# A change to a kernel

A Trainium2 kernel in raw Bass. Each change is traced through the code before it is run; then its result is given, and at the end why.

## The inputs

The reference program's inputs, by name, type and shape:

~~~text
x: float32 [4, 256, 128]
ctx_1024: float32 [4, 64, 128]
mask_BxSxS2_ik0: int32 [4, 256, 64]
mask_SxS2_fk0: float32 [256, 64]
L0_xattn_W_kv: float32 [128, 256]
L0_xattn_b_kv: float32 [256]
L0_xattn_W_q: float32 [128, 128]
L0_xattn_b_q: float32 [128]
L0_xattn_W_o: float32 [128, 128]
L0_xattn_b_o: float32 [128]
L0_ffn_centroids: float32 [16, 128]
L0_ffn_expert_biases: float32 [16]
L0_ffn_Wr: float32 [16, 128, 128]
L0_ffn_br: float32 [16, 128]
L0_ffn_Ws: float32 [2, 128, 128]
L0_ffn_bs: float32 [2, 128]
L1_xattn_ln_gamma: float32 [128]
L1_xattn_ln_beta: float32 [128]
L1_xattn_w_q: float32 [128, 1024]
L1_xattn_w_kv: float32 [128, 2048]
L1_xattn_w_out: float32 [1024, 128]
L1_xattn_b_out: float32 [128]
L1_xattn_gate: float32 [1]
L1_ffn_gate_w: float32 [128, 32]
L1_ffn_shared_gate_w: float32 [128, 256]
L1_ffn_shared_up_w: float32 [128, 256]
L1_ffn_shared_down_w: float32 [256, 128]
L1_ffn_routed_gate_w: float32 [32, 128, 256]
L1_ffn_routed_up_w: float32 [32, 128, 256]
L1_ffn_routed_down_w: float32 [32, 256, 128]
L2_xattn_wq: float32 [128, 128]
L2_xattn_bq: float32 [128]
L2_xattn_wk: float32 [128, 128]
L2_xattn_bk: float32 [128]
L2_xattn_wv: float32 [128, 128]
L2_xattn_bv: float32 [128]
L2_xattn_wo: float32 [128, 128]
L2_xattn_bo: float32 [128]
L2_ffn_g1: float32 [128]
L2_ffn_g2: float32 [128]
L2_ffn_Wq: float32 [128, 128]
L2_ffn_Wkc: float32 [32, 128]
L2_ffn_Wvc: float32 [32, 128]
L2_ffn_Wo: float32 [128, 128]
L2_ffn_Wr: float32 [8, 128]
L2_ffn_expert_bias: float32 [8]
L2_ffn_sW1: float32 [128, 128]
L2_ffn_sW2: float32 [128, 128]
L2_ffn_sW3: float32 [128, 128]
L2_ffn_eW1: float32 [8, 128, 128]
L2_ffn_eW2: float32 [8, 128, 128]
L2_ffn_eW3: float32 [8, 128, 128]
L3_xattn_Wq: float32 [128, 128]
L3_xattn_Wkv: float32 [256, 128]
L3_xattn_Wout: float32 [128, 128]
L3_ffn_centroids: float32 [8, 128]
L3_ffn_ln_g: float32 [8, 128]
L3_ffn_ln_b: float32 [8, 128]
L3_ffn_w1: float32 [8, 128, 512]
L3_ffn_b1: float32 [8, 512]
L3_ffn_w2: float32 [8, 512, 128]
L3_ffn_b2: float32 [8, 128]
~~~

## The kernel

This version passes the check below. Parts that the changes do not touch are left out, as marked.

~~~python
from contextlib import ExitStack
import numpy as np
import concourse.bass as bass
from concourse import mybir
F32 = mybir.dt.float32
BF16 = mybir.dt.bfloat16
I32 = mybir.dt.int32
U32 = mybir.dt.uint32
ALU = mybir.AluOpType
ACT = mybir.ActivationFunctionType
X = mybir.AxisListType.X
P = 128
B, S, D = 4, 256, 128
# ... lines 14 to 16 left out
BANK = 512
# ... lines 18 to 21 left out
STACK = PAIR * len(Q_PARTS)
E5, E6 = 1e-5, 1e-6
LN = (1.0, E5)
LN_LN = (1.0 + E5, E5 * E5)
LN_RMS = (1.0 + E6, E6 * E5)
CONSTS = [("ident", 128), ("count_ge", 128), ("ones", 128), ("headmask16", 16), ("headmask4", 4), ("headmask2", 2), ("pairmask", 2), ("sumrow", 128),
          ("cosq", 256), ("sinq", 256), ("rot", 128), ("expdesc", 32), ("token_at", 8), ("tile_end", 7),
          ("expert_at", 32), ("step_at", 40), ("neghalf", 8)]
PATTERNS = [("i64rep", 512), ("neghead16", 1024), ("neghead4", 1024), ("neghead8", 512)]
L0A = [("a0wk", 128), ("a0wv", 128), ("a0wq", 128), ("a0wo", 256), ("a0bv", 128), ("a0bo", 128),
       ("a0bk", 1), ("a0bq", 1)]
L0F = [("f0wr", 2048), ("f0ws", 256), ("f0cent", 16), ("f0eb", 16), ("f0br", 128)]
L1A = [("a1wk", 1024), ("a1wv", 1024), ("a1wq", 1024), ("a1wo", 1024), ("a1bo", 128), ("a1g", 1),
       ("a1b", 1), ("a1gate", 1)]
L1S = [("f1gw", 32), ("f1sgu", 512), ("f1sd", 256)]
L2A = [("a2wk", 128), ("a2wv", 128), ("a2wq", 128), ("a2wo", 256), ("a2bv", 128), ("a2bo", 128),
       ("a2bk", 1), ("a2bq", 1)]
L2F = [("f2g1", 1), ("f2g2", 1), ("f2wq", 128), ("f2wkc", 128), ("f2wvc", 32), ("f2wo", 128), ("f2wr", 8),
       ("f2eb", 8), ("f2w1", 1152), ("f2w3", 1152), ("f2w2", 1152)]
L3A = [("a3wk", 128), ("a3wv", 128), ("a3wq", 128), ("a3wo", 256), ("f3cent", 8), ("f3g", 8), ("f3b", 8),
       ("f3b1", 32), ("f3b2", 1024)]
L1M = 32 * 768
L3M = 8 * 1024
EARLY = 28 * 768
WORK = 11264
GROUPS = [("consts", CONSTS), ("patterns", PATTERNS), ("l0a", L0A), ("l0f", L0F), ("l1a", L1A), ("l1s", L1S),
          ("l2a", L2A), ("l2f", L2F), ("l3a", L3A)]
def words(group):
    return sum(n for _, n in group)
class Signal:
    def __init__(self, handle):
        self.handle, self.done = handle, 0
class Program:
    def __init__(self, nc, ctx, dram):
        self.nc, self.ctx, self.dram, self.signals = nc, ctx, dram, {}
        def sb(name, n, dt=F32):
            return ctx.enter_context(nc.sbuf_tensor(name, [P, n], dt))
        self.sb = sb
        self.c = {}
        self.loads = []
        self.work = sb("work", WORK)
        self.wmoe = sb("wmoe", L1M)
        late = L3M
        for name, group in GROUPS:
            if name == "patterns":
                t = self.work[:, 0:words(group)]
            elif name == "l0f":
                t = self.wmoe[:, EARLY:EARLY + words(group)]
            elif name in ("l2a", "l2f", "l3a"):
                t = self.wmoe[:, late:late + words(group)]
                late += words(group)
            else:
                t = sb(name, words(group))[:, :]
            at = 0
            for part, n in group:
                self.c[part] = t[:, at:at + n]
                at += n
            self.loads.append((name, t))
        self.xl = self.wmoe[:, late:late + 1024]
        self.x = sb("x", 1024)
        self.xn = sb("xn", 1024)
        self.xnT = sb("xnT", 1024)
        self.ctxn = sb("ctxn", 256)
        self.ctxT = sb("ctxT", 512)
        self.small = sb("small", 2048)
        self.maskT0 = self.work[:, 4096:5120].bitcast(I32)
        self.maskT3 = self.work[:, 5120:5376]
        self.mb = sb("mb", 1024, BF16)
        self.mb3 = sb("mb3", 768, BF16)
        self.i64 = sb("i64", 512, BF16)
        self.i64big = sb("i64big", 512, BF16)
        self.nh = {16: sb("nh16", 1024, BF16), 4: sb("nh4", 1024, BF16), 8: sb("nh8", 512, BF16)}
        self.identb = sb("identb", 128, BF16)
        self.ps = ctx.enter_context(nc.psum_tensor("ps", [P, 8, BANK], F32))
        self.load_sem = {}
        for name in ["x", "ctx", "mask"] + [n for n, _ in self.loads] + ["moe1", "moe1b", "moe3"]:
            self.load_sem[name] = ctx.enter_context(nc.semaphore(f"loaded_{name}"))
    def sig(self, name):
        if name not in self.signals:
            self.signals[name] = Signal(self.ctx.enter_context(self.nc.semaphore(name)))
# ... lines 102 to 107 stand in the diff
        def _(sp):
            order = dict(k.loads)
            sp.dma_start(order["consts"], k.dram["consts"]).then_inc(k.load_sem["consts"], 16)
            sp.dma_start(order["patterns"], k.dram["patterns"]).then_inc(k.load_sem["patterns"], 16)
            sp.dma_start(k.x[:, :], k.dram["x"]).then_inc(k.load_sem["x"], 16)
            sp.dma_start(k.ctxn[:, :], k.dram["ctx"]).then_inc(k.load_sem["ctx"], 16)
            sp.dma_start(order["l0a"], k.dram["l0a"]).then_inc(k.load_sem["l0a"], 16)
            sp.dma_start(k.maskT0[0:SC, :], k.dram["mask0"]).then_inc(k.load_sem["mask"], 16)
            for half in range(2):
                sp.dma_start(k.maskT3[half * SC:(half + 1) * SC, :], k.dram["mask3"]).then_inc(k.load_sem["mask"], 16)
def constants(k):
    c = k.c
    cast, split, turned = k.sig("cast"), k.sig("split"), k.sig("turned")
    with k.nc.Block() as block:
        @block.vector
        def _(dve):
            dve.wait_ge(k.load_sem["consts"], 16)
            dve.tensor_copy(k.i64[:, :], c["i64rep"])
            dve.tensor_scalar(k.i64big[:, :], c["i64rep"], BIG, None, ALU.mult)
            dve.tensor_copy(k.nh[16][:, :], c["neghead16"])
            dve.tensor_copy(k.nh[4][:, :], c["neghead4"])
            dve.tensor_copy(k.nh[8][:, :], c["neghead8"])
            dve.tensor_copy(k.identb[:, :], c["ident"])
            dve.wait_ge(k.load_sem["mask"], 48)
            dve.tensor_scalar(k.mb[0:SC, :], k.maskT0[0:SC, :], 0.0, None, ALU.is_equal)
            rest = k.small[:, 0:256]
            low, high = slice(0, SC), slice(SC, P)
            dve.tensor_copy(k.mb3[:, 256:512], k.maskT3).then_inc(split.handle, 1)
            dve.tensor_copy(k.mb3[low, 0:256], k.maskT3[low, :])
            dve.wait_ge(split.handle, split.done + 1)
            dve.tensor_tensor(rest, k.maskT3, k.mb3[:, 256:512], ALU.subtract).then_inc(split.handle, 1)
            dve.wait_ge(split.handle, split.done + 2)
            dve.tensor_copy(k.mb3[high, 0:256], rest[high, :])
            dve.tensor_copy(k.mb3[:, 512:768], rest).then_inc(split.handle, 1)
            dve.wait_ge(split.handle, split.done + 3)
            dve.tensor_tensor(k.mb3[low, 256:512], rest[low, :], k.mb3[low, 512:768], ALU.subtract)
        @block.tensor
        def _(pe):
            pe.wait_ge(k.load_sem["consts"], 16)
            pe.wait_ge(k.load_sem["ctx"], 16)
            for i in range(2):
                pe.transpose(k.ps[:, 0, i * P:(i + 1) * P], k.ctxn[:, i * P:(i + 1) * P],
                             c["ident"]).then_inc(turned.handle, 1)
        @block.scalar
        def _(act):
            act.wait_ge(turned.handle, turned.done + 2)
            v = k.ctxT[:, :].rearrange("p (b two s) -> p b two s", b=B, two=2)
            for i in range(2):
                act.activation(v[:, :, i, :], k.ps[:, 0, 0:256].rearrange("p (b s) -> p b s", b=B), ACT.Copy)
    split.done += 3
    turned.done += 2
def norm_turn(k, outs, turned_src=0, scale=None, bias=None, eps=1e-5, turn_it=True):
    stats, aggr, var, rstd, normed, turned = (k.sig(n) for n in (
        "ln_stats", "ln_aggr", "ln_var", "ln_rstd", "normed", "turned"))
    st = k.small[:, 0:48].rearrange("p (t s) -> p t s", s=6)
    mv = k.small[:, 48:64].rearrange("p (t s) -> p t s", s=2)
    n = len(outs)
    ve = k.small[:, 64:64 + 8 * n].rearrange("p (o t) -> p o t", o=n)
    rs = k.small[:, 96:96 + 8 * n].rearrange("p (o t) -> p o t", o=n)
    x3 = k.tiles(k.x)
    order = [turned_src] + [o for o in range(n) if o != turned_src]
    src = k.tiles(outs[turned_src][0])
    with k.nc.Block() as block:
        @block.vector
        def _(dve):
            for t in range(TILES):
                dve.bn_stats(st[:, t, :], x3[:, t, :]).then_inc(stats.handle, 1)
            for t in range(TILES):
                dve.wait_ge(stats.handle, stats.done + t + 1)
                dve.bn_aggr(mv[:, t, :], st[:, t, :]).then_inc(aggr.handle, 1)
            dve.wait_ge(aggr.handle, aggr.done + TILES)
            for o in range(n):
                dve.tensor_scalar(ve[:, o], mv[:, :, 1], outs[o][1][0], outs[o][1][1], ALU.mult,
                                  ALU.add).then_inc(var.handle, 1)
            dve.wait_ge(rstd.handle, rstd.done + 1)
            for o in order:
                for t in range(TILES):
                    dve.tensor_scalar(k.tiles(outs[o][0])[:, t, :], x3[:, t, :], mv[:, t, 0:1], rs[:, o, t:t + 1],
                                      ALU.subtract, ALU.mult).then_inc(normed.handle, 1)
                if o == turned_src and turn_it:
# ... lines 188 to 278 left out
class Core:
    def __init__(self, k, heads, hd, keys):
# ... lines 281 to 290 left out
        self.stacked = hd == 8
        if self.stacked:
# ... lines 293 to 301 left out
        if self.stacked:
# ... lines 303 to 313 left out
        if self.stacked:
# ... lines 315 to 529 left out
            project_v(k, a, pe, wv, vproj)
        @block.scalar
        def _(act):
            for h in range(2):
                act.wait_ge(proj.handle, proj.done + h + 1)
                act.activation(raw[h], k.ps[:, h, :], ACT.Identity,
                               bias=bq if bq is not None else 0.0).then_inc(kept.handle, 1)
                if not rope:
                    act.activation(parts[h][:, 0], k.ps[:, h, :], ACT.Identity,
                                   bias=bq if bq is not None else 0.0).then_inc(first.handle, 1)
            for h in range(2):
                if rope:
                    act.wait_ge(step.handle, step.done + 2 * h + 2)
                    act.activation(parts[h][:, 0], raw[h], ACT.Copy).then_inc(first.handle, 1)
                act.wait_ge(left.handle, left.done + h + 1)
                act.activation(parts[h][:, 1], raw[h], ACT.Copy).then_inc(second.handle, 1)
        @block.gpsimd
        def _(pool):
            pool.memset(a.v, 0.0).then_inc(cleared.handle, 1)
            if row is not None:
                add_row(k, pool, k.x, row)
            pool.wait_ge(k_fetched.handle, k_fetched.done + 16 * len(K_PARTS))
            spread(pool, 3)
        @block.vector
        def _(dve):
            sin = c["sinq"][:, None, :].to_broadcast([P, 2, S])
            cos = c["cosq"][:, None, :].to_broadcast([P, 2, S])
            tmp = k.small[:, 0:512].rearrange("p (b s) -> p b s", s=S)
            for h in range(2):
                if rope:
                    q = raw[h].rearrange("p (b s) -> p b s", s=S)
                    dve.wait_ge(rot.handle, rot.done + h + 1)
                    if h:
                        dve.wait_ge(step.handle, step.done + 2 * h)
                    dve.tensor_tensor(q, q, cos, ALU.mult)
                    dve.tensor_tensor(tmp, k.ps[:, 2 + h, :].rearrange("p (b s) -> p b s", s=S), sin,
                                      ALU.mult).then_inc(step.handle, 1)
                    dve.wait_ge(step.handle, step.done + 2 * h + 1)
                    dve.tensor_tensor(q, q, tmp, ALU.add).then_inc(step.handle, 1)
            for h in range(2):
                dve.wait_ge(first.handle, first.done + h + 1)
                dve.tensor_tensor(raw[h], raw[h], parts[h][:, 0], ALU.subtract).then_inc(left.handle, 1)
            for h in range(2):
                dve.wait_ge(second.handle, second.done + h + 1)
                dve.tensor_tensor(parts[h][:, 2], raw[h], parts[h][:, 1], ALU.subtract).then_inc(third.handle, 1)
            place_values_stacked(k, a, dve, bv, cleared, vproj)
            dve.wait_ge(k_fetched.handle, k_fetched.done + 16 * len(K_PARTS))
            for b in range(B - 1):
                spread(dve, b)
        @block.sync
        def _(sp):
            for q in range(3):
                fetch_part(sp, a.kgot, K_PARTS, q, k.dram["kparts"], k_sent, k_fetched)
            for q, there in enumerate((first, second, third)):
                sp.wait_ge(there.handle, there.done + 2)
                send_part(sp, a.parts, q, k.dram["qparts"], sent)
                if q:
                    fetch_part(sp, a.qst, Q_PARTS, q - 1, k.dram["qparts"], sent, fetched)
            fetch_part(sp, a.qst, Q_PARTS, 2, k.dram["qparts"], sent, fetched)
    for s in sent + k_sent:
        s.done += 16
    k_fetched.done += 16 * len(K_PARTS)
    vproj.done += B
    cleared.done += 1
    for s in (proj, kept, first, left, second, third):
        s.done += 2
    if rope:
        rot.done += 2
        step.done += 4
def weigh_stacked(k, a, mask, scale, wo, dst, mT):
    made, expd, summed, kept, moved, inverted, normed, out_made, added = (k.sig(n) for n in (
        "st_made", "expd", "pv_done", "pv_kept", "sums_moved", "recipd", "o_done", "wo_made", "wo_added"))
    nh = k.nh[a.heads]
    pairs = a.ct // 2
    raw = [k.small[:, 1024 + i * 512:1024 + (i + 1) * 512] for i in range(2)]
    d3 = k.tiles(dst)
    with k.nc.Block() as block:
        @block.tensor
        def _(pe):
            for b in range(B + 3):
                if b < B:
                    for i in range(pairs):
                        n = b * pairs + i
                        if n >= 4:
                            pe.wait_ge(expd.handle, expd.done + n - 3)
                        for jj in range(2):
                            j = 2 * i + jj
                            out = k.ps[:, n % 4, jj * 256:(jj + 1) * 256]
                            for m, (by_key, ident) in enumerate(mask):
                                pe.matmul(out, ident[:, 0:P], by_key(b, 0, S), start=m == 0, stop=False)
                            pe.matmul(out, a.kst[0:STACK, b, j * P:(j + 1) * P], a.qst[0:STACK, b, j, :],
                                      start=not mask, stop=False)
# ... lines 622 to 627 stand in the diff
                    if c0:
                        pe.wait_ge(inverted.handle, inverted.done + c0)
                    pe.matmul(k.ps[:, 6, :], k.c["sumrow"], raw[c0 % 2], start=True, stop=True).then_inc(moved.handle, 1)
                if b >= 3:
                    c0 = b - 3
                    pe.wait_ge(normed.handle, normed.done + c0 + 1)
                    if c0:
                        pe.wait_ge(added.handle, added.done + c0)
                    for tl in range(2):
                        for ch in range(2):
                            at = ch * 256 + tl * P
                            ins = pe.matmul(k.ps[:, 7, tl * P:(tl + 1) * P], a.oT[c0][:, at:at + P],
                                            wo[:, ch * P:(ch + 1) * P], start=ch == 0, stop=ch == 1)
                    ins.then_inc(out_made.handle, 1)
                if 1 <= b < B + 1:
                    c0 = b - 1
                    pe.wait_ge(expd.handle, expd.done + pairs * b)
                    if c0 >= 2:
                        pe.wait_ge(kept.handle, kept.done + c0 - 1)
                    for j in range(a.ct):
                        row = j % 4 * 32
                        ins = pe.matmul(k.ps[row:row + 32, 4 + c0 % 2, j // 4 * 256:(j // 4 + 1) * 256],
                                        a.v[:, c0, j, :], a.probs[:, c0 % 2, j, :], start=True, stop=True)
                    ins.then_inc(summed.handle, 1)
        @block.scalar
        def _(act):
            for b in range(B + 1):
                for i in range(pairs if b < B else 0):
                    n = b * pairs + i
                    act.wait_ge(made.handle, made.done + n + 1)
                    act.activation(a.probs[:, b % 2, 2 * i:2 * i + 2, :],
                                   k.ps[:, n % 4, :].rearrange("p (j n) -> p j n", j=2), ACT.Exp,
                                   scale=scale).then_inc(expd.handle, 1)
                if b:
                    c0 = b - 1
                    act.wait_ge(summed.handle, summed.done + c0 + 1)
                    if c0 >= 2:
                        act.wait_ge(normed.handle, normed.done + c0 - 1)
                    act.activation(raw[c0 % 2], k.ps[:, 4 + c0 % 2, :], ACT.Copy).then_inc(kept.handle, 1)
        @block.vector
        def _(dve):
            for b in range(2, B + 3):
                if b < B + 2:
                    c0 = b - 2
                    dve.wait_ge(moved.handle, moved.done + c0 + 1)
                    dve.reciprocal(a.oT[c0], k.ps[:, 6, :]).then_inc(inverted.handle, 1)
                    dve.wait_ge(inverted.handle, inverted.done + c0 + 1)
                    dve.tensor_tensor(a.oT[c0], a.oT[c0], raw[c0 % 2], ALU.mult).then_inc(normed.handle, 1)
                if b >= 3:
                    c0 = b - 3
                    dve.wait_ge(out_made.handle, out_made.done + c0 + 1)
                    x = d3[:, 2 * c0:2 * c0 + 2, :]
                    dve.tensor_tensor(x, k.ps[:, 7, 0:256].rearrange("p (t d) -> p t d", d=D), x,
                                      ALU.add).then_inc(added.handle, 1)
    made.done += B * pairs
    expd.done += B * pairs
    for s in (summed, kept, moved, inverted, normed, out_made, added):
        s.done += B
def attend(k, a, mask, scale, wo, dst):
    nc, c = k.nc, k.c
    ct, cols, heads, hd = a.ct, a.cols, a.heads, a.hd
    banks = cols // BANK
# ... lines 690 to 696 stand in the diff
            for t in range(TILES):
                if a.stacked and t == 0:
                    pe.wait_ge(fetched.handle, fetched.done + 16 * len(Q_PARTS))
                if t >= slots:
                    pe.wait_ge(topped.handle, topped.done + t - slots + 1)
                tok = slice(t % 2 * P, (t % 2 + 1) * P)
                for n in range(banks):
                    out = k.ps[:, banks * (t % slots) + n, :]
                    if a.stacked:
                        for m, (by_key, ident) in enumerate(mask):
                            pe.matmul(out, by_key(t // 2, t % 2 * P, P), ident, start=m == 0, stop=False)
                        for j in range(4 * n, 4 * n + 4):
                            ins = pe.matmul(out[:, j % 4 * P:(j % 4 + 1) * P], a.qst[0:STACK, t // 2, j, tok],
                                            a.kst[0:STACK, t // 2, j * P:(j + 1) * P], start=not mask, stop=not mask or j % 4 == 3)
                    elif a.groups == 1:
                        ins = pe.matmul(out, a.qT[:, t // 2, 0, tok], a.kblk[:, t // 2, n * BANK:(n + 1) * BANK],
                                        start=True, stop=True)
                    else:
                        for j in range(4):
# ... lines 716 to 721 stand in the diff
                dve.wait_ge(scored.handle, scored.done + t + 1)
                b0 = banks * (t % slots)
                dve.tensor_reduce(mx3[:, t, :], k.ps[:, b0:b0 + banks, :].rearrange("p b (h s) -> p (b h) s", s=a.keys),
                                  X, ALU.max).then_inc(topped.handle, 1)
    scored.done += TILES
    topped.done += TILES
    if a.stacked:
        fetched.done += 16 * len(Q_PARTS)
    step, turned = k.sig("max_step"), k.sig("turned")
    rest = k.small[:, 128:128 + TILES * heads].rearrange("p (t h) -> p t h", h=heads)
    parts = k.mparts[:, 0:TILES * 3 * heads].rearrange("p (t q h) -> p t q h", q=3, h=heads)
    mT = k.mT[0:3 * heads, :]
    psb = k.ps[:, 0:2, :].rearrange("p b n -> p (b n)").bitcast(BF16)
    with nc.Block() as block:
        @block.vector
        def _(dve):
            dve.tensor_copy(parts[:, :, 0, :], mx3).then_inc(step.handle, 1)
            dve.wait_ge(step.handle, step.done + 1)
            dve.tensor_tensor(rest, mx3, parts[:, :, 0, :], ALU.subtract).then_inc(step.handle, 1)
            dve.wait_ge(step.handle, step.done + 2)
            dve.tensor_copy(parts[:, :, 1, :], rest).then_inc(step.handle, 1)
            dve.wait_ge(step.handle, step.done + 3)
            dve.tensor_tensor(parts[:, :, 2, :], rest, parts[:, :, 1, :], ALU.subtract).then_inc(step.handle, 1)
            dve.wait_ge(turned.handle, turned.done + TILES)
# ... lines 746 to 751 stand in the diff
                             k.identb[:, :]).then_inc(turned.handle, 1)
    step.done += 4
    turned.done += TILES
    if a.stacked:
        weigh_stacked(k, a, mask, scale, wo, dst, mT)
        return
    made, expd, summed, freed, recipd = (k.sig("st_made"), k.sig("expd"), k.sig("pv_done"), k.sig("o_done"),
                                         k.sig("recipd"))
    pairs = ct // 2
    nh = k.nh[heads]
    if a.keys == SC:
        vw = 2 * (hd + 1)
        per = min(ct, BANK // vw // 2 * 2) if hd == 64 else ct
        per = 2 if hd == 64 else ct
        vcols = per * vw
    else:
        per, vcols = ct, heads * (hd + 1)
    obanks = ct // per
    with nc.Block() as block:
        @block.tensor
        def _(pe):
            for b in range(B + 1):
                if b < B:
                    for i in range(pairs):
                        n = b * pairs + i
                        if n >= 4:
                            pe.wait_ge(expd.handle, expd.done + n - 3)
                        for jj in range(2):
                            j = 2 * i + jj
                            out = k.ps[:, n % 4, jj * 256:(jj + 1) * 256]
                            pe.matmul(out, a.kblk[:, b, j * P:(j + 1) * P], a.qT[:, b, a.group(j), :],
                                      start=True, stop=False)
                            ins = pe.matmul(out, nh[0:3 * heads, j * P:(j + 1) * P], mT[:, b * S:(b + 1) * S],
                                            start=False, stop=True)
                        ins.then_inc(made.handle, 1)
                if b >= 1:
                    c0 = b - 1
                    pe.wait_ge(expd.handle, expd.done + pairs * b)
                    for tl in range(2):
                        t = 2 * c0 + tl
                        if t >= 2:
                            pe.wait_ge(freed.handle, freed.done + t - 1)
                        for j in range(ct):
                            lhs = a.probs[:, c0 % 2, j, tl * P:(tl + 1) * P]
                            bank = 4 + (t % 2) * obanks + j // per
                            if a.keys == SC:
                                ins = pe.matmul(k.ps[:, bank, (j % per) * vw:(j % per + 1) * vw], lhs,
                                                a.v[:, c0, j, :], start=True, stop=True)
                            else:
                                ins = pe.matmul(k.ps[:, bank, j // 2 * (hd + 1):(j // 2 + 1) * (hd + 1)], lhs,
                                                a.v[:, 2 * c0 + j % 2, :], start=j % 2 == 0, stop=j % 2 == 1)
                        ins.then_inc(summed.handle, 1)
        @block.scalar
        def _(act):
            for b in range(B):
                if b >= 2:
                    act.wait_ge(summed.handle, summed.done + 2 * (b - 1))
                for i in range(pairs):
                    n = b * pairs + i
                    act.wait_ge(made.handle, made.done + n + 1)
                    act.activation(a.probs[:, b % 2, 2 * i:2 * i + 2, :],
                                   k.ps[:, n % 4, :].rearrange("p (j n) -> p j n", j=2), ACT.Exp,
                                   scale=scale).then_inc(expd.handle, 1)
        @block.vector
        def _(dve):
            rec = k.small[:, 256:256 + 2 * heads]
            for t in range(TILES):
                dve.wait_ge(summed.handle, summed.done + t + 1)
                b0 = 4 + (t % 2) * obanks
                hb = heads // obanks
                acc = k.ps[:, b0:b0 + obanks, 0:vcols].rearrange("p b (h c) -> p b h c", c=hd + 1)
                r = rec[:, (t % 2) * heads:(t % 2 + 1) * heads].rearrange("p (b h o) -> p b h o", b=obanks, o=1)
                if obanks == 1:
                    acc, r = acc[:, 0], r[:, 0]
                    out = a.o[t].rearrange("p (h c) -> p h c", c=hd)
                    parts_ = [(acc, r, out, [P, heads, hd])]
                else:
                    out = a.o[t].rearrange("p (b h c) -> p b h c", b=obanks, c=hd)
                    parts_ = [(acc[:, i], r[:, i], out[:, i], [P, hb, hd]) for i in range(obanks)]
                for n_, (pa, pr, po, shape) in enumerate(parts_):
# ... lines 832 to 836 left out
    expd.done += B * pairs
# ... lines 838 to 906 left out
def softmax_top2(k, lg, e, bias, hot1, hot2, p1, p2, scratch):
    step, expd = k.sig("gate_step"), k.sig("gate_exp")
# ... lines 909 to 912 left out
    with k.nc.Block() as block:
        @block.vector
        def _(dve):
# ... lines 916 to 921 left out
            dve.wait_ge(expd.handle, expd.done + 1)
# ... lines 923 to 933 left out
        def _(act):
            act.wait_ge(step.handle, n0 + 3)
            act.activation(lg, lg, ACT.Exp).then_inc(expd.handle, 1)
    step.done += 17
    expd.done += 1
# ... lines 939 to 951 left out
    step, turned, made, done = k.sig("lin_step"), k.sig("turned"), k.sig("lin_made"), k.sig("lin_done")
# ... lines 953 to 1022 left out
def routing(k, e, w, score, rows):
# ... lines 1024 to 1028 left out
    step, expd, made = k.sig("route_step"), k.sig("gate_exp"), k.sig("route_made")
# ... lines 1030 to 1033 left out
    with nc.Block() as block:
        @block.vector
        def _(dve):
# ... lines 1037 to 1039 left out
            dve.wait_ge(expd.handle, expd.done + 1)
# ... lines 1041 to 1095 left out
        def _(act):
            act.wait_ge(step.handle, n0 + 5)
            act.activation(score, top, ACT.Exp, scale=-1.0).then_inc(expd.handle, 1)
# ... lines 1099 to 1104 left out
    expd.done += 1
# ... lines 1106 to 1190 left out
        _, values = nc.values_load_multi_w_load_instructions(
            wi[0:1, bass.ds(i + 40 * row, n)], engines=(kind,), min_val=0, max_val=top,
            skip_runtime_bounds_check_because="routing() clamps the table, whose entries count comparisons")
        return values
    PE, ACTE, DVE = mybir.EngineType.PE, mybir.EngineType.Activation, mybir.EngineType.DVE
# ... lines 1196 to 1410 left out
def build(nc, dram):
    with ExitStack() as ctx:
# ... lines 1413 to 1537 left out
        step, expd = k.sig("gate_step"), k.sig("gate_exp")
        n0 = step.done
        with nc.Block() as block:
            @block.vector
            def _(dve):
                s = step.handle
                dve.tensor_tensor(p2, p2, p1, ALU.subtract).then_inc(s, 1)
                dve.wait_ge(expd.handle, expd.done + 1)
# ... lines 1546 to 1556 left out
            def _(act):
                act.wait_ge(step.handle, n0 + 1)
                act.activation(p2, p2, ACT.Exp).then_inc(expd.handle, 1)
        step.done += 6
        expd.done += 1
# ... lines 1562 to 1572 left out
        mask3 = [(lambda b, at, n: k.mb3[:, at:at + n], k.i64[:, :]),
                 (lambda b, at, n: k.mb3[0:SC, 256 + at:256 + at + n], k.i64[0:SC, :])]
# ... lines 1575 to 1673 left out
        both = np.concatenate([i[f"L2_ffn_eW{n}"], i[f"L2_ffn_sW{n}"][None]])
# ... lines 1675 to 1707 left out
~~~

## The check

Each version is built for the chip and then run in the instruction-level simulator with its race detector on. The run must end, and the outputs must be finite and agree with the reference within bounds. A version can fail by a data race, a semaphore race, a deadlock, NaN or inf, wrong values, a read of memory that it has not written, or a refusal by the build. The simulator fills memory that was never written with NaN and refuses most reads of bytes that still belong to an earlier tile.

## Change 1, to the kernel above

~~~diff
--- before.py
+++ after.py
@@ -102,6 +102,9 @@
         return self.signals[name]
     def tiles(self, t):
         return t[:, 0:1024].rearrange("p (t d) -> p t d", d=P)
+def keep_busy(k, pe, times, n=BANK):
+    for _ in range(times):
+        pe.matmul(k.ps[:, 7, BANK - n:BANK], k.identb[:, :], k.i64[:, 0:n], start=True, stop=True)
 def start_loads(k):
     with k.nc.Block() as block:
         @block.sync
@@ -622,6 +625,8 @@
                             ins = pe.matmul(out, nh[0:3 * a.heads, j * P:(j + 1) * P], mT[:, b * S:(b + 1) * S],
                                             start=False, stop=True)
                         ins.then_inc(made.handle, 1)
+                if b >= B:
+                    keep_busy(k, pe, 6, 256)
                 if 2 <= b < B + 2:
                     c0 = b - 2
                     pe.wait_ge(kept.handle, kept.done + c0 + 1)
@@ -690,7 +695,7 @@
     scored, topped, fetched = k.sig("scored"), k.sig("topped"), k.sig("q_fetched")
     mx = k.small[:, 0:TILES * heads]
     mx3 = mx.rearrange("p (t h) -> p t h", h=heads)
-    slots = 4
+    slots = 3 if a.stacked else 4
     with nc.Block() as block:
         @block.tensor
         def _(pe):
@@ -716,6 +721,8 @@
                             ins = pe.matmul(out[:, j * P:(j + 1) * P], a.qT[:, t // 2, j, tok],
                                             a.kblk[:, t // 2, j * P:(j + 1) * P], start=True, stop=True)
                 ins.then_inc(scored.handle, 1)
+                if a.stacked:
+                    keep_busy(k, pe, 2)
         @block.vector
         def _(dve):
             for t in range(TILES):
@@ -746,6 +753,7 @@
             dve.tensor_copy(mT[:, :], psb[0:3 * heads, 0:1024])
         @block.tensor
         def _(pe):
+            keep_busy(k, pe, 4)
             pe.wait_ge(step.handle, step.done + 4)
             for t in range(TILES):
                 pe.transpose(psb[0:3 * heads, t * P:(t + 1) * P], parts[:, t].rearrange("p q h -> p (q h)"),
~~~

### Trace

1. The diff, in order.
 - `keep_busy` is new: `times` matmuls from `k.identb` and `k.i64[:, 0:n]` into `k.ps[:, 7, BANK - n:BANK]`, start and stop both True, no wait or increment.
 - `weigh_stacked`, PE: `if b >= B: keep_busy(k, pe, 6, 256)`, bank 7 columns 256:512.
 - `attend`: `slots = 3 if a.stacked else 4`.
 - `attend`, score block: `keep_busy(k, pe, 2)` after each `t` when stacked, whole bank 7.
 - `attend`, maximum-parts block: `keep_busy(k, pe, 4)` before the wait on `step`, in every mode.

2. Are the operands legal and written? `identb` is [128, 128] bf16 and `i64` is [128, 512] bf16. `constants` writes both in full with `dve.tensor_copy`. The output is 128 partitions by 512 or 256 fp32 columns, at most 2 KiB, inside one bank. TensorE reads SBUF and writes PSUM here, and that is legal. No SBUF is added.

3. Does the score block still keep its slots apart? In the stacked mode, `weigh_stacked` places `j // 4 * 256` inside one 512-column bank, so `ct` is 8, `cols` is 1024 and `banks` is 2. With three slots, t=0,1,2 use banks 0-1, 2-3 and 4-5. At t=3, PE waits for `topped.done + 1` and rewrites banks 0-1. At t=4 it waits for +2, and at t=7 for +5 before banks 2-3. DVE computes `b0 = banks * (t % slots)` from the same variable. The increments remain eight on each side. Bank 7 is used by neither scores nor reductions, so two full-width fillers per trip touch only their own bank.

4. Can the four fillers in the next block meet a read of bank 7? Unstacked scores keep four slots and may use bank 7, but DVE consumed them in the preceding `nc.Block()`. The kernel also uses `mx3` at the start of this block with no fresh wait on `topped`, so it relies on the block boundary as an ordering point. Inside the block, the transposes use columns 0:1024 of `psb`, bank 0, and DVE copies those after `turned.done + TILES`. No printed access inside this block uses bank 7 except the fillers.

5. Which accesses share bank 7 in `weigh_stacked`? PE writes `k.ps[:, 7, tl * P:(tl + 1) * P]`, columns 0:256, then increments `out_made`. DVE waits for it, reads `k.ps[:, 7, 0:256]` and increments `added`. PE protects its next output with `if c0: pe.wait_ge(added.handle, added.done + c0)`. The filler stands before that wait in program order.

6. PE trips by hand, B=4.
 - b=0 to 3: no filler. At b=3, c0=0, PE writes columns 0:256 and raises `out_made` to 1. It then waits for `expd` 12 and computes values for c0=2.
 - b=4: six fillers are issued first. Only later come the `kept` 3 and `inverted` 2 waits for c0=2, then `normed` 2 and `added` 1.
 - b=5: six fillers again, before `kept` 4, `inverted` 3, `normed` 3 and `added` 2. Output c0=1 from b=4 may still be under DVE's read.
 - b=6: six fillers, then `normed` 4 and `added` 3. Output c0=2 from b=5 may still be under read.

7. Does some earlier wait imply the read has ended? For b=4, the last earlier waits are `normed` 1 and `expd` 12. DVE reads output 0 in its b=3 trip, after `moved` 2, the second reciprocal and multiply, and `out_made` 1. `normed` 1 precedes that read, and `expd` comes from ACT, whose waits on `made` and `summed` up to `expd` 12 require no `added` increment. For b=5, PE has waited for `added` 1 only, while DVE can be adding output 1. Nothing orders those fillers against that read.

8. Does the column split close it? The bytes are disjoint: 256:512 against 0:256. The partitions are the same 128, so all four quadrants of bank 7 coincide. The Trainium skill's PSUM page says that a TensorE write and a VectorE read of one bank and quadrant at the same time raise a collision even at disjoint columns, and that semaphores should guard bank by quadrant. The split does not remove the conflict.

9. Could the filler also damage sums through its start flag? The PSUM page gives that flag a whole-bank clear of status bits, not data. Each `tl` group finishes both `ch` matmuls before any filler on the same queue, and MATMULs complete in program order. The stored sums survive, so this suspicion closes.

10. Deadlock: the fillers wait on nothing and every old count is intact. The remaining concern is the bank 7 pair at b=4, 5 and 6 in `weigh_stacked`, unordered by any wait. The forecast is a PSUM bank conflict reported as a data race, with the doubt that a detector working by bytes would see disjoint columns.

Verdict before the run: it fails with a data race (chance of passing: 34 in 100).

### Result

The version failed with a data race.

~~~text
PsumBankConflict: PSUM bank conflict (core 0): DVE READ(ps) and the earlier PE WRITE(ps) both use PSUM bank 7, partitions 0-31, and nothing orders them: the earlier instruction is PE instruction #257 and engine DVE is only synchronized with PE instructions through #243.
Prior Instruction I-709 :  PE Matmult out=[dt.float32@ps_set+3840:[[4096, 128], [1, 256]]] in=[dt.bfloat16@i64_set:[[512, 128], [1, 256]], dt.bfloat16@identb_set:[[128, 128], [1, 128]]] start_tensor_calc=True stop_tensor_calc=True tile_size=(128, 128) tile_position=(0, 0) 
Current Instruction I-811 : DVE TensorTensor wait:S[wo_made]>=1 out=[dt.float32@x_set:[[1024, 128], [1, 256]]] in=[dt.float32@ps_set+3584:[[4096, 128], [1, 256]], dt.float32@x_set:[[1024, 128], [1, 256]]] op=AluOpType.add  update:S[wo_added]++1
~~~

## Trying a fix

Steps 6 to 8 found it. PE #257, I-709, is a b=4 filler at `ps_set+3840` (7*512+256); DVE I-811, `wo_made>=1`, reads output 0 at +3584. The repair here orders each trip's fillers after the preceding output's `added` increment.

~~~diff
--- before.py
+++ after.py
@@ -627,4 +627,5 @@
                         ins.then_inc(made.handle, 1)
                 if b >= B:
+                    pe.wait_ge(added.handle, added.done + b - 3)
                     keep_busy(k, pe, 6, 256)
                 if 2 <= b < B + 2:
~~~

At b=4, 5 and 6 the new waits ask for `added` 1, 2 and 3, covering outputs 0, 1 and 2. Their DVE reads need `moved` 2, 3 and 4 and `out_made` 1, 2 and 3, all issued by the preceding PE trip, so no cycle appears. The next read follows the fillers through its own `out_made`. Totals stay unchanged. The remaining risk is a second fault in left-out code or in the other fillers. Chance of passing: 92 in 100.

The patched version passed the check.

The pass confirms `added` 1, 2 and 3 before the three filler groups; the patched version was not run on a chip. It cures the fault. At b=4 and 5 it also holds the `sumrow` matmul behind the preceding output's add (the value matmuls at b=4 already stood behind `added.done + c0`), and at b=4, 5 and 6 the fillers no longer overlap that add. The later `added.done + c0` wait now asks for the same counts and could go; that was not tried.

## Why change 1 failed

The deciding rule is in the Trainium skill's PSUM page: TensorE and VectorE accesses must be ordered by bank and 32-partition quadrant, whatever columns they use. Before the change, the output matmuls were PE's only writes to bank 7 in `weigh_stacked`, and from the second output on each came after `added.done + c0`.

A run on a chip could go wrong if the accesses overlap: that page reports an error and mostly wrong data for colliding reads. That overlap is not run here.

The trace in hindsight. The forecast before the change was run was right. Steps 7 and 8 decided it. Step 7 is false in "the last earlier waits are `normed` 1 and `expd` 12": for c0=2, PE then also waits for `kept.done + c0 - 1`, which is `kept` 1. ACT raises that, and it implies no `added`, so the finding stands. Step 6 likewise leaves this wait out. Step 3's `ct` 8 and `banks` 2 were inferred, since the lines setting `a.ct` and `a.cols` are left out; the 14 instructions after #243 up to #257 fit eight value matmuls and six fillers, so the named write is likely the sixth filler. The result settles step 10's doubt about a detector working by bytes. The b=5 and b=6 pairs were not reported; the patched version orders those as well.

To carry over. When dummy matmuls are added beside live PSUM work, check that each other engine's access to that bank and quadrant is ordered against the filler, either before it or after it, because separate columns do not separate the accesses.
